# A change to a kernel

A Trainium2 kernel in raw Bass for eight cores. Each change is traced through the code before it is run; then its result is given, and at the end why.

## The inputs

From the reference program:

~~~python
kernel_name = 'mk_hybrid_d1_jaxref_r8_d0d799'
~~~

The reference program's inputs, by name, type and shape, before any split over the cores:

~~~text
L0_attn_a_x: float32 [4, 512, 256]
L0_attn_a_Wq_sem: float32 [128, 256]
L0_attn_a_Wk_sem: float32 [128, 256]
L0_attn_a_Wq_geo: float32 [128, 256]
L0_attn_a_Wk_geo: float32 [128, 256]
L0_attn_a_Wv: float32 [256, 256]
L0_attn_a_Wo: float32 [256, 256]
L0_attn_b_Wqg: float32 [256, 3072]
L0_attn_b_Wkv: float32 [256, 3072]
L0_attn_b_Wo: float32 [2048, 256]
L0_attn_b_ls_iaw: float32 [16]
L0_attn_b_ls_hws: float32 [16]
L0_ffn_w1: float32 [704, 256]
L0_ffn_w2: float32 [704, 256]
L0_ffn_w3: float32 [256, 704]
~~~

## The kernel

This version passes the check below. Parts that the changes do not touch are left out, as marked.

~~~python
from contextlib import ExitStack
import concourse.bass as bass
from concourse import mybir
F32 = mybir.dt.float32
F32R = mybir.dt.float32r
BF16 = mybir.dt.bfloat16
ALU = mybir.AluOpType
ACT = mybir.ActivationFunctionType
AX = mybir.AxisListType
P = 128
B, S, DM = 4, 512, 256
H = 16
NCORES = 8
HALVES = NCORES // B
OWN = S // HALVES
TB, TO = S // P, OWN // P
KD = DM // P
# ... lines 18 to 34 left out
def program(nc, x, consts, own, wqk, wv, wo_a, w12, w3, wb, wq, ls, out):
    ctx = ExitStack()
    with ctx:
# ... lines 38 to 42 left out
        xT_hi = sb("xT_hi", [P, KD, S], F32R)
# ... lines 44 to 114 left out
        xo_hi = sb("xo_hi", [P, KD, OWN], F32R)
        xo_lo = sb("xo_lo", [P, KD, OWN], F32R)
        pick = sb("pick", [P, HALVES, KD, OWN])
# ... lines 118 to 124 left out
        q_hi = [sb(f"q_hi{i}", [P, 2, OWN], F32R) for i in range(2)]
        q_lo = [sb(f"q_lo{i}", [P, 2, OWN], F32R) for i in range(2)]
# ... lines 127 to 133 left out
        relu = [sb(f"relu{hh}", [P, TB, OWN]) for hh in range(2)]
        attn = [sb(f"attn{hh}", [P, TB, OWN]) for hh in range(2)]
        silu = sb("silu", [P, 2, OWN])
        gate = [sb(f"gate{i}", [P, 2, OWN]) for i in range(2)]
        agg2 = [sb(f"agg2{hh}", [P, OWN]) for hh in range(2)]
        gated = [sb(f"gated{hh}", [P, OWN]) for hh in range(2)]
        g_hi = [sb(f"g_hi{hh}", [P, OWN], F32R) for hh in range(2)]
        g_lo = [sb(f"g_lo{hh}", [P, OWN], F32R) for hh in range(2)]
# ... lines 142 to 145 left out
        bank = [psum[:, i * 512:(i + 1) * 512] for i in range(8)]
# ... lines 147 to 185 left out
        (relu_set, attn_set, agg2_set, gated_set, g_hi_set, g_lo_set) = (sem(n) for n in (
            "relu_set", "attn_set", "agg2_set", "gated_set", "g_hi_set", "g_lo_set"))
        (nsq_set, npow_set, norm_set, weight_set, tanh_set, factor_set, x_b) = (sem(n) for n in (
            "nsq_set", "npow_set", "norm_set", "weight_set", "tanh_set", "factor_set", "x_b"))
# ... lines 190 to 217 left out
        AGG_BANKS = [7, 5]
        KSS_BANK, KSS_AT = 5, OWN
        NSS_BANK, NSS_AT = 7, OWN
# ... lines 221 to 224 left out
        FFN_TOK = (S, OWN)
        def ln_rows(u):
            return xres if u < 3 else res
        def ln_out(u):
            return (xT_hi, xT_lo) if u < 3 else (xo_hi, xo_lo)
# ... lines 230 to 240 left out
        def _(sp):
# ... lines 242 to 295 left out
        def _(pool):
# ... lines 297 to 307 left out
            def ln_rstd_of(u):
                for h in range(2):
                    tiles, _, done = ln_half(u, h)
# ... lines 311 to 436 left out
            def output_norms(p):
                pool.wait_ge(nsq_set, p + 1)
# ... lines 439 to 494 left out
        def _(act):
# ... lines 496 to 576 left out
            def attended_high():
                act.wait_ge(at_tr, 1)
                act.activation(xT_hi[:, 0, :], bank[TR_BANK], ACT.Copy).then_inc(at_hi, 1)
# ... lines 580 to 584 left out
            def attended_half_high(r):
                act.wait_ge(at_tr, 2 + r)
                act.activation(xT_hi[:, 1, 2 * r * P:2 * (r + 1) * P], bank[LAST_AT[r]][:, 0:2 * P], ACT.Copy).then_inc(at_hi, 1)
# ... lines 588 to 637 left out
            def scores_relu(p, hh, j):
# ... lines 639 to 644 left out
                act.activation(relu[hh][:, j, :], bank[SIM_BANKS[j // 2]][:, (j % 2) * OWN:(j % 2 + 1) * OWN], ACT.Relu,
# ... lines 646 to 655 left out
            def queries_out(p):
# ... lines 657 to 659 left out
                act.activation(qsq[:, :, :].rearrange("p a d -> p (a d)"), bank[YB][:, (p % 2) * OWN:(p % 2 + 1) * OWN], ACT.Square).then_inc(qsq_set, 1)
# ... lines 661 to 669 left out
            def gates_out(p):
# ... lines 671 to 673 left out
                if p >= 2:
                    act.wait_ge(gated_set, 2 * (p - 1))
                act.activation(gate[p % 2][:, :, :].rearrange("p h t -> p (h t)"), silu[:, :, :].rearrange("p h t -> p (h t)"),
                               ACT.Tanh).then_inc(gate_set, 1)
            def aggregate_squares(p, hh):
# ... lines 679 to 681 left out
                act.activation(agg2[hh][:, :], bank[AGG_BANKS[hh]][:, 0:OWN], ACT.Square).then_inc(agg2_set, 1)
            def gated_high(p, hh):
                act.wait_ge(gated_set, 2 * p + hh + 1)
# ... lines 685 to 730 left out
        def _(dve):
            def ln_stat(u, h, summed=None):
                tiles, _, done = ln_half(u, h)
# ... lines 734 to 801 left out
            def ternary_down(first, last):
                dve.wait_ge(below_set, 3)
                at = slice(first, last)
                done = dve.scalar_tensor_tensor(quantized[2][:, at], raw[2][:, at], thr[:, 1, 2:3], quantized[2][:, at].bitcast(F32),
# ... lines 806 to 846 left out
            def attended_low():
                dve.wait_ge(at_hi, 1)
                dve.tensor_tensor(xT_lo[:, 0, :], bank[TR_BANK], xT_hi[:, 0, :].bitcast(F32), ALU.subtract).then_inc(at_lo, 1)
# ... lines 850 to 859 left out
            def attended_half_low(r):
                at = slice(2 * r * P, 2 * (r + 1) * P)
                dve.wait_ge(at_hi, 2 + r)
                dve.tensor_tensor(xT_lo[:, 1, at], bank[LAST_AT[r]][:, 0:2 * P], xT_hi[:, 1, at].bitcast(F32), ALU.subtract).then_inc(at_lo, 1)
# ... lines 864 to 955 left out
            def queries_normalised(p):
# ... lines 957 to 959 left out
                dve.tensor_tensor(qn[:, :, :, :],
                                  bank[YB][:, (p % 2) * OWN:(p % 2 + 1) * OWN].rearrange("p (a o d) -> p a o d", a=4, o=1).broadcast_to([P, 4, 2, DK]),
# ... lines 962 to 979 left out
            def gate_aggregate(p, hh):
                dve.wait_ge(agg2_set, 2 * p + hh + 1)
# ... lines 982 to 984 left out
                dve.tensor_tensor(gated[hh][:, :], bank[AGG_BANKS[hh]][:, 0:OWN], gate[p % 2][:, hh, :], ALU.mult).then_inc(gated_set, 1)
            def output_squares(p):
# ... lines 987 to 989 left out
                dve.tensor_scalar(nsq[:, :, :].rearrange("p h t -> p (h t)"), bank[NSS_BANK][:, NSS_AT:NSS_AT + 2 * TO], NORM_EPS ** 2, None,
                                  ALU.max).then_inc(nsq_set, 1)
# ... lines 992 to 1053 left out
        def _(pe):
            def ln_transpose_half(u, h):
                tiles, _, done = ln_half(u, h)
# ... lines 1057 to 1071 left out
            for _ in range(16):
                pe.matmul(bank[TR_BANK], xT_lo[:, 0, 0:P], xT_lo[:, 0, :], start=True, stop=True)
            def keep_warm(n, to):
                for _ in range(n):
                    pe.matmul(bank[to], woa_hi[:, 0, 0:P], woa_hi[:, :, :].rearrange("p k c -> p (k c)"), start=True, stop=True)
            def warm_ones(n):
                for _ in range(n):
# ... lines 1079 to 1084 left out
            def project_parts(g):
                def tile(kind, products):
                    to = bank[PJ_BANKS[g][kind]]
                    for i in products:
                        w, xt = ((big_hi, xT_hi), (big_hi, xT_lo), (big_lo, xT_hi))[i]
# ... lines 1090 to 1114 left out
            def project_tokens(i):
# ... lines 1116 to 1120 left out
                for t in (2 * i, 2 * i + 1):
                    last = split_product(bank[V_BANKS[i]][:, (t % 2) * DM:(t % 2 + 1) * DM],
                                         lambda k: (xT_hi[:, k, t * P:(t + 1) * P], xT_lo[:, k, t * P:(t + 1) * P]),
# ... lines 1124 to 1275 left out
            def attention_out(c, r):
                pe.wait_ge(at_lo, 2 + r if c else 1)
                for t in (2 * r, 2 * r + 1):
                    for i, (x_t, w) in enumerate(((xT_hi, woa_hi), (xT_hi, woa_lo), (xT_lo, woa_hi))):
# ... lines 1280 to 1297 left out
            def ffn_pe(v):
                n_tok = FFN_TOK[v]
                src = ((xT_hi, xT_lo), (xo_hi, xo_lo))[v]
# ... lines 1301 to 1324 left out
                            last.then_inc(dn_half, 1)
                    if f < NF - 1:
                        last.then_inc(dn_mm, 1)
                ln_transpose(2 * v + 1)
                if v == 0:
                    for h in range(2):
                        add_rows(bank[DOWN_BANKS[h]], 2 * h)
                else:
                    keep_warm(4, 0)
                pe.wait_ge(ln_lo, KD * (2 * v + 2))
                for f in range(NF):
                    up(f)
                    if f >= 2:
                        down(f - 2)
                for f in range(NF - 2, NF):
                    down(f)
            keep_warm(12, 0)
            pe.wait_ge(wq_set, 2)
            pe.wait_ge(x_a, 2)
            ffn_pe(0)
            keep_warm(12, 0)
            ln_transpose(2)
            pe.wait_ge(ident_set, HALVES)
            pe.wait_ge(x_f, 2)
            for k in range(KD):
                for t in range(TO):
                    c = k * OWN + t * P
                    for i in range(HALVES):
                        last = pe.matmul(bank[OWN_BANK][:, c:c + P], xn[:, i * TO + t, k * P:(k + 1) * P], own_ident[:, i, :],
                                         start=(i == 0), stop=(i == HALVES - 1))
            last.then_inc(own_tr, 1)
            pe.wait_ge(ln_lo, 3 * KD)
            def weights(p, c, n):
                return lambda k: (wcols(w_hi[p % 2], k, c, n), wcols(w_lo[p % 2], k, c, n))
            def batch_tokens(k):
                return xT_hi[:, k, :], xT_lo[:, k, :]
            def own_tokens(k):
                return xo_hi[:, k, :], xo_lo[:, k, :]
            def project_keys(p):
                pe.wait_ge(w_lo_set, 3 * p + 2)
                if p >= 1:
                    pe.wait_ge(qt_lo, p)
                split_product(bank[XB], weights(p, KC, 2 * DK), batch_tokens).then_inc(k_mm, 1)
            def project_queries(p):
                if p % 2:
                    return
                pe.wait_ge(qw_lo_set, p // 2 + 1)
                if p == 0:
                    pe.wait_ge(own_lo, 1)
                else:
                    pe.wait_ge(qn_set, p)
                of_pair = bank[YB].rearrange("p (u t c) -> p u t c", u=2, t=TO)
                for t in range(TO):
                    last = split_product(of_pair[:, :, t, :],
                                         lambda k: (xo_hi[:, k, t * P:(t + 1) * P], xo_lo[:, k, t * P:(t + 1) * P]),
                                         lambda k: tuple(w[:, k * QW:(k + 1) * QW].rearrange("p (u c) -> p u c", u=2) for w in (qw_hi, qw_lo)))
                last.then_inc(q_mm, 1)
            def project_values(p, i):
                if p >= 1:
                    pe.wait_ge(v_copied, 2 * (p - 1) + i + 1)
                    pe.wait_ge(vsq_set, 2 * (p - 1) + i + 1)
                for t in (2 * i, 2 * i + 1):
                    last = split_product(psum[:, V_AT + t * 2 * DV:V_AT + (t + 1) * 2 * DV],
                                         lambda k: (xT_hi[:, k, t * P:(t + 1) * P], xT_lo[:, k, t * P:(t + 1) * P]),
                                         weights(p, VC, 2 * DV))
                last.then_inc(kv_mm, 1)
            def project_gates(p):
                pe.wait_ge(w_lo_set, 3 * p + 3)
                if p >= 2:
                    pe.wait_ge(x_b, 2 * (p - 1))
                for hh in range(2):
                    last = split_product(bank[ZB][:, hh * OWN:(hh + 1) * OWN], weights(p, GC + hh * DV, DV), own_tokens)
                last.then_inc(g_mm, 1)
            def key_squares(p):
                pe.wait_ge(ksq_set, p + 1)
                if p >= 1:
                    pe.wait_ge(relu_set, 8 * (p - 1) + 6)
                for j in range(TB):
                    at = KSS_AT + 2 * j
                    last = pe.matmul(bank[KSS_BANK][:, at:at + 2], ksq[:, j * P:(j + 1) * P], headsum[:, :],
# ... lines 1405 to 1410 stand in the diff
                    for t in range(TO):
                        last = pe.transpose(bank[XB][:, hh * OWN + t * P:hh * OWN + (t + 1) * P],
                                            qn[:, 2 * t + hh, :, :].rearrange("p o d -> p (o d)"), ident)
                last.then_inc(qt_mm, 1)
            def similarities(p, hh, i):
                if hh == 0 and i == 0:
                    pe.wait_ge(qt_lo, p + 1)
                    pe.wait_ge(kmax_set, p + 1)
                    if p == 0:
                        pe.wait_ge(q_zero, 2)
                    if p >= 1:
                        pe.wait_ge(gated_set, 2 * p)
                used = 8 * p + 4 * hh + 2 * i - 2
                if used > 0:
                    pe.wait_ge(relu_set, used)
                for j in (2 * i, 2 * i + 1):
                    to = bank[SIM_BANKS[i]][:, (j % 2) * OWN:(j % 2 + 1) * OWN]
                    k_t = kst[p % 2][hh]
                    pe.matmul(to, k_t[:, j * P:(j + 1) * P], q_hi[p % 2][:, hh, :], start=True, stop=False)
                    last = pe.matmul(to, k_t[:, j * P:(j + 1) * P], q_lo[p % 2][:, hh, :], start=False, stop=True)
                last.then_inc(sim_mm, 1)
            def aggregate(p, hh):
                if hh == 0:
                    pe.wait_ge(v_copied, 2 * (p + 1))
                if hh == 0 and p >= 1:
                    pe.wait_ge(nsq_set, p)
                if hh == 1 and p + 1 < NPAIR:
                    pe.wait_ge(kmax_set, p + 2)
                for j in range(TB):
                    pe.wait_ge(attn_set, 4 * p + 2 * hh + j // 2 + 1)
                    last = pe.matmul(bank[AGG_BANKS[hh]][:, 0:OWN], vsb[p % 2][:, j, hh, :], attn[hh][:, j, :],
                                     start=(j == 0), stop=(j == TB - 1))
                last.then_inc(agg_mm, 1)
            def output_squares(p):
                pe.wait_ge(agg2_set, 2 * p + 2)
                pe.wait_ge(gated_set, 2 * p + 1)
                for hh in range(2):
                    for t in range(TO):
                        at = NSS_AT + TO * hh + t
                        last = pe.matmul(bank[NSS_BANK][:, at:at + 1], agg2[hh][:, t * P:(t + 1) * P], ones[:, 0:1], start=True, stop=True)
                last.then_inc(ss_mm, 1)
            def project_out(p, hh):
                n = 2 * p + hh
                to = bank[out_bank(n)]
                pe.wait_ge(wo_lo_set, p + 1)
                pe.wait_ge(g_lo_set, n + 1)
                if hh == 0 and p + 1 < NPAIR:
                    pe.wait_ge(silu_set, p + 2)
                if 1 <= n < H - 1:
                    pe.wait_ge(x_b, n)
                for t in range(TO):
                    tok = slice(t * P, (t + 1) * P)
                    for i, (g, w) in enumerate(((g_hi, wo_hi), (g_hi, wo_lo), (g_lo, wo_hi))):
                        last = pe.matmul(to[:, t * DM:(t + 1) * DM], g[hh][:, tok], w[:, p % 3, hh, :], start=(i == 0), stop=(i == 2))
                last.then_inc(o_mm, 1)
            for p in range(-1, NPAIR + 1):
                nxt, cur, prv = p + 1 < NPAIR, 0 <= p < NPAIR, p >= 1
                if cur:
                    similarities(p, 0, 0)
                    similarities(p, 0, 1)
                if p < 0:
                    project_keys(p + 1)
                    project_queries(p + 1)
                    key_squares(p + 1)
                elif nxt:
                    project_keys(p + 1)
                if cur and not nxt:
                    keep_warm(5, XB)
                if cur:
                    similarities(p, 1, 0)
                if nxt:
                    project_values(p + 1, 0)
                if cur:
                    similarities(p, 1, 1)
                if nxt:
                    project_values(p + 1, 1)
                    if cur:
                        key_squares(p + 1)
                    transpose_queries(p + 1)
                    if not cur:
# ... lines 1491 to 1539 left out
def kernel(**inputs):
# ... lines 1541 to 1546 left out
    out = nc.dram_tensor("out_x", (OWN, DM), F32, kind="ExternalOutput").ap()
# ... lines 1548 to 1550 left out
~~~

## The check

Each version is built for the chip and then run in the instruction-level simulator with its race detector on. The run must end, and the outputs must be finite and agree with the reference within bounds. A version can fail by a data race, a semaphore race, a deadlock, NaN or inf, wrong values, a read of memory that it has not written, or a refusal by the build. The simulator fills memory that was never written with NaN and refuses most reads of bytes that still belong to an earlier tile. The race detector takes semaphore waits and drains, with what follows from them, as order. Queue order serves between TensorE's matmuls and transposes, except in the row-tile case below; on another engine it does not order a compute instruction's write after an earlier compute instruction's read, whatever the distance. It also counts as data races, when nothing orders them, two engines on one PSUM bank and 32-partition quadrant, reads included; two matmuls from different row tiles of one tiling mode into one bank and quadrant; and two Pool instructions in which different Q7 cores both read or both write the same 16 partitions, the cores being counted from each operand's start partition. A wait on an engine's compute instruction covers its earlier compute instructions. Most reads of SBUF or PSUM bytes last written under another tensor's name are refused, padding included.

## Change 1, to the kernel above

~~~diff
--- before.py
+++ after.py
@@ -1405,6 +1405,12 @@
                                      start=True, stop=True)
                 last.then_inc(kss_mm, 1)
             def transpose_queries(p):
+                if p >= 1:
+                    pe.wait_ge(nsq_set, p - 1)
+                    pe.wait_ge(gated_set, 2 * p - 1)
+                    pe.wait_ge(agg2_set, 2 * p - 1)
+                    for _ in range(4):
+                        pe.matmul(bank[AGG_BANKS[0]][:, 0:OWN], xT_hi[:, 0, 0:P], xT_hi[:, 0, 0:OWN], start=True, stop=True)
                 pe.wait_ge(k_lo_set, 2 * (p + 1))
                 pe.wait_ge(qn_set, p + 1)
                 for hh in range(2):
~~~

### Trace

1. The diff has one hunk, at the head of `transpose_queries(p)` on the PE queue. For `p >= 1` it adds waits `nsq_set >= p - 1`, `gated_set >= 2p - 1` and `agg2_set >= 2p - 1`. It then adds four matmuls into `bank[7][:, 0:256]` (`AGG_BANKS[0]` is 7, OWN = 512/2 = 256). They use `xT_hi[:, 0, 0:P]` as stationary operand and `xT_hi[:, 0, 0:OWN]` as moving operand, and carry no increment.

2. Operands. Stationary is 128 by 128 F32R and moving is 128 by 256 F32R, both from SBUF. The output is 256 fp32 columns, or 1024 bytes, inside one 2 KiB bank. `xT_hi` already serves as a matmul operand, as `xT_hi[:, k, t*P:(t+1)*P]` in `project_values` and through `batch_tokens` in `project_keys`. By `transpose_queries(1)` it has been read by `project_keys(0)`, so its bytes are written. Shapes and contents are legal.

3. Which argument is passed? The loop is `for p in range(-1, NPAIR + 1)` and calls `transpose_queries(p + 1)` under `if nxt`. Let L be the loop index, so the argument is L + 1. At L = -1 the argument is 0 and the new block is skipped. At L = 0 the argument is 1, and the waits are `nsq_set >= 0`, `gated_set >= 1` and `agg2_set >= 1`. At L = 3 they are 3, 7 and 7. In general the gated and agg2 waits are 2L + 1.

4. Who raises `gated_set` to 1? The DVE's `gate_aggregate(p, hh)` ends in `.then_inc(gated_set, 1)`, after `dve.wait_ge(agg2_set, 2 * p + hh + 1)`. The consumers fit this count: `gated_high` waits for `2 * p + hh + 1`, and `similarities(p, 0, 0)` for `2 * p`. Value 1 therefore means `gate_aggregate(0, 0)` finished, and value 2L + 1 means `gate_aggregate(L, 0)` finished.

5. Who raises `agg2_set` to 1? ACT's `aggregate_squares(0, 0)`, which squares `bank[AGG_BANKS[0]][:, 0:OWN]`, the result of the PE's `aggregate(0, 0)`. Lines 679 to 681, where its wait would stand, are left out. `aggregate` ends in `.then_inc(agg_mm, 1)`, and both readers of that bank need its sum, so the passing version must order them after it.

6. Is `aggregate(0, 0)` ahead of `transpose_queries(1)` on the PE queue? The printed calls of iteration L = 0 are, in order: `similarities(0,0,0)`, `similarities(0,0,1)`, `project_keys(1)`, `similarities(0,1,0)`, `project_values(1,0)`, `similarities(0,1,1)`, `project_values(1,1)`, `key_squares(1)`, `transpose_queries(1)`. None of them calls `aggregate`. Iteration L = -1 has `cur` false, and no score for pair 0 exists then, so `attn_set` could not serve an aggregate there.

7. Could `aggregate(0, ...)` sit in a later iteration, so that this order does not matter? A later place is still behind the new wait. Moreover, `similarities(1, 0, 0)` opens iteration 1 with `pe.wait_ge(gated_set, 2)`, so both aggregates of pair 0 must be issued in iteration 0. The only room left is in lines 1491 onward, after `transpose_queries(1)`.

8. The cycle follows. The PE sequencer stops at `pe.wait_ge(gated_set, 1)`. `gated_set` stays 0 until the DVE passes `agg2_set >= 1`; that needs ACT's square of pair 0, half 0; and that needs `aggregate(0, 0)`, queued on the PE behind the stopped wait. Each engine's instruction stream runs its waits in order, so the PE cannot step past.

9. Does the `nsq_set` wait behave differently? At L = 0 it asks for 0 and passes. At L = 3 it asks for 3, the count after `output_squares(2)` was consumed. `aggregate(3, 0)` would wait for 3 too, so this one is consistent with finished work. Only the two other counts name the current pair rather than the previous one, whose last value is 2L.

10. Bank 7 use. The added matmuls carry `start=True`, and `aggregate(p, 0)` opens its own group with `start=(j == 0)`, so the dummy data would be overwritten. NSS results share bank 7 at columns from 256, and `nsq_set >= L` covers the DVE's read of them. No race comes earlier, since the added matmuls are never reached.

11. Weighing: the stop at the first call with argument 1 is certain on every schedule, and precedes any effect of the new matmuls. The forecast is a deadlock with the PE held on `gated_set >= 1` in iteration 0.

Verdict before the run: it deadlocks (chance of passing: 3 in 100).

### Result

The version deadlocked.

~~~text
DeadlockException: Deadlock detected!
simulate(): machine quiescent with 12 timeline(s) still parked — deadlock:
  Core 0: ACT waits for PE, PE waits for DVE, DVE waits for ACT.
  Core 0: ACT is stuck at I-909 (Activation, kernel.py:693): qt_mm (Sem211) is 1 and must be >= 2. PE I-3211 (Matmult, kernel.py:1418) would add 1, but comes 9 instructions after I-3201, where PE is stuck; 6 more instructions would add to it.
  Core 0: PE is stuck at I-3201 (EventSemaphore, just before kernel.py:1413): gated_set (Sem242) is 0 and must be >= 1. DVE I-1830 (TensorTensor, kernel.py:985) would add 1, but comes 5 instructions after I-1822, where DVE is stuck; 15 more instructions would add to it.
  Core 0: DVE is stuck at I-1822 (TensorTensor, kernel.py:1006): qt_hi (Sem229) is 1 and must be >= 2. ACT I-909 (Activation, kernel.py:693) would add 1, but ACT is stuck at it; 6 more instruction
~~~

## Trying a fix

Step 9 names the fault: at L = 0 the PE (I-3201) wants `gated_set >= 1`, the current pair's count. The message shows DVE I-1822 blocked earlier, on `qt_hi >= 2`, through ACT I-909 and `qt_mm`. Both `2 * p - 1` counts must become the previous pair's, `2 * p - 2`.

~~~diff
--- before.py
+++ after.py
@@ -1408,6 +1408,6 @@
                 if p >= 1:
                     pe.wait_ge(nsq_set, p - 1)
-                    pe.wait_ge(gated_set, 2 * p - 1)
-                    pe.wait_ge(agg2_set, 2 * p - 1)
+                    pe.wait_ge(gated_set, 2 * p - 2)
+                    pe.wait_ge(agg2_set, 2 * p - 2)
                     for _ in range(4):
                         pe.matmul(bank[AGG_BANKS[0]][:, 0:OWN], xT_hi[:, 0, 0:P], xT_hi[:, 0, 0:OWN], start=True, stop=True)
~~~

The gated count is now the one that `similarities(p - 1, 0, 0)` already awaited, and it implies the squares. Bank 7's earlier readers are then finished. The risk is `nsq_set >= p - 1`: it deadlocks if `output_squares(p - 2)` is issued after these transposes. Its own wait for `gated_set` would be redundant there, so a place in the preceding iteration is likelier. Chance of passing: 77 in 100.

The patched version passed the check.

The pass confirms that counts of `2 * p - 2` close the cycle in the simulator; the patched version was not run on a chip. It cures the fault, and calls 1 to 7 keep their four matmuls. At p = 1 the forecast's "already awaited" is off: `similarities(0, 0, 0)` has no `gated_set` wait, and the count is 0. The forecast guessed where `output_squares` is issued; the run bears out that `nsq_set` can be met. No other place needs mending.

## Why change 1 failed

A wait must not ask for a count that only work behind it in the same queue can bring about. The rule comes from the code's queue order and the message. Before the change, `transpose_queries(p)` had no wait on the gates of the pair in progress, so its transposes could release ACT and then DVE. Only semaphore waits on in-order engine streams are involved, so a chip would hang too.

The trace in hindsight. The forecast was right. Steps 3, 4 and 8 decided it: the first unmet wait is `gated_set >= 1` in iteration 0. The ring found, through `aggregate(0, 0)`, is not the one reported, which runs through this call's own transposes; the trace did not follow those. Its ring is nonetheless likely a second real one, since `similarities(1, 0, 0)` needs `gated_set` 2.

Step 5 inferred ACT's wait, and step 7 the aggregate's place, from printed code around left-out lines. Step 10 left bank 7 safety to the waits; the patched version, with the same four matmuls and earlier-pair waits, settles that for the checker.

To carry over. When a wait is added inside a function called with the next index, translate its count into the caller's iteration, then check that the work raising it does not depend on anything the same queue issues later, including the function's own output.
